# A change to a kernel

A Trainium2 kernel in raw Bass. Each change is traced through the code before it is run; then its result is given, and at the end why.

## The inputs

From the reference program:

~~~python
kernel_name = 'mk_adaln_d1_jaxref_r8_9651f8'
~~~

The reference program's inputs, by name, type and shape:

~~~text
L0_attn_x: float32 [16, 256, 128]
L0_attn_Wq: float32 [128, 128]
L0_attn_bq: float32 [128]
L0_attn_Wk: float32 [128, 128]
L0_attn_bk: float32 [128]
L0_attn_Wv: float32 [128, 128]
L0_attn_bv: float32 [128]
L0_attn_Wo: float32 [128, 128]
L0_attn_bo: float32 [128]
L0_attn_W1: float32 [128, 512]
L0_attn_b1: float32 [512]
L0_attn_W2: float32 [512, 128]
L0_attn_b2: float32 [128]
L0_attn_g1: float32 [128]
L0_attn_beta1: float32 [128]
L0_attn_g2: float32 [128]
L0_attn_beta2: float32 [128]
L0_ffn_W_r: float32 [128, 128]
L0_ffn_W_k: float32 [128, 128]
L0_ffn_W_v: float32 [128, 128]
L0_ffn_mu_r: float32 [128]
L0_ffn_mu_k: float32 [128]
L0_c: float32 [16, 128]
L0_wmod: float32 [128, 768]
~~~

## The kernel

This version passes the check below. Parts that the changes do not touch are left out, as marked.

~~~python
from contextlib import ExitStack
import numpy as np
import concourse.bass as bass
from concourse import mybir
F32 = mybir.dt.float32
BF16 = mybir.dt.bfloat16
ALU = mybir.AluOpType
ACT = mybir.ActivationFunctionType
S, L, D = 16, 256, 128
NC = L // 128
H, DH = 16, 8
FF = 4
# ... lines 13 to 19 stand in the diff
R_W, K_W = range(2)
BV_PARTS = ((0, 2), (2, 8), (8, 16))
GM_PARTS = ((0, 2), (2, 6), (6, 11), (11, 16))
LAST = S - 1
def build(nc, a, out, scratch):
    with ExitStack() as ctx:
        def sb(name, shape, dt=F32):
            return ctx.enter_context(nc.sbuf_tensor(name, shape, dt))
        def sem(name):
            return ctx.enter_context(nc.semaphore(name))
        banks = [ctx.enter_context(nc.psum_tensor(f"bank{i}", [128, 512], F32)) for i in range(8)]
# ... lines 31 to 33 left out
        w1, w2 = w12[:, 0, :], w12[:, 1, :].rearrange("p (f d) -> p f d", f=FF)
        mix_w = sb("mix_w", [128, 3, D])
# ... lines 36 to 40 left out
        headmask = sb("headmask", [128, H, DH])
# ... lines 42 to 68 left out
        n1 = [sb(f"n1_{p}", [128, NC, D]) for p in range(2)]
# ... lines 70 to 78 left out
        ksum = a_sb[:, D:D + 1]
        kv_raw = sb("kv_raw", [128, D])
        kvs = sb("kvs", [128, D + H])
        den = sb("den", [128, NC, H])
        rden = sb("rden", [128, NC, H])
        att = sb("att", [128, NC, D])
        attT = sb("attT", [128, L])
        ny = sb("ny", [128, NC, D])
        x1T = sb("x1T", [128, L])
# ... lines 88 to 94 stand in the diff
        tanh_r = sb("tanh_r", [128, NC, D])
        relu_k = sb("relu_k", [128, L])
        ksqT = sb("ksqT", [128, L])
        wv_gate = [sb(f"wv_gate{p}", [128, D]) for p in range(4)]
        prod = sb("prod", [128, NC, D])
        out_sb = [sb(f"out_sb{p}", [128, NC, D]) for p in range(2)]
        xb_last = sb("xb_last", [128, NC, D])
# ... lines 102 to 112 stand in the diff
        rstd = {n: sb(f"rstd_{n}", [128, NC]) for n in NORMS}
        x_in = [sem(f"x_in{i}") for i in range(3)]
        cols_loaded, kq_loaded = sem("cols_loaded"), sem("kq_loaded")
        wmod_loaded = [sem(f"wmod_loaded{i}") for i in range(2)]
        wvo_loaded, w12_loaded, mix_loaded = map(sem, ("wvo_loaded", "w12_loaded", "mix_loaded"))
        bv_loaded, bias_loaded, bv_stored, rows_stored = map(sem, ("bv_loaded", "bias_loaded", "bv_stored", "rows_stored"))
        bv_in = [sem(f"bv_in{i}") for i in range(len(BV_PARTS))]
        gm_in = [sem(f"gm_in{i}") for i in range(len(GM_PARTS))]
        stored = [sem(f"stored{p}") for p in range(2)]
        stored_last = [sem(f"stored_last{c}") for c in range(NC)]
        const_pool, const_dve = sem("const_pool"), sem("const_dve")
        tanh_c_ok, silu_ok = sem("tanh_c_ok"), sem("silu_ok")
        warm_ok, gates_turned, rows_ok = sem("warm_ok"), sem("gates_turned"), sem("rows_ok")
        cols_mm, bv_mm, bias_mm, b1_mm = map(sem, ("cols_mm", "bv_mm", "bias_mm", "b1_mm"))
        bq_ok, b1_ok = sem("bq_ok"), sem("b1_ok")
        parts, cols_ok, bv_ok = sem("parts"), sem("cols_ok"), sem("bv_ok")
        gate_ok, shift_cols = sem("gate_ok"), sem("shift_cols")
        (hT_mm, u_mm, x1T_mm, v_mm, k_mm, q_mm, attT_mm, w1a_mm, w1b_mm, h2T_mm, y_mm, aks_mm, z_mm, r_mm,
         kk_mm, kv_mm) = map(sem, ("hT_mm u_mm x1T_mm v_mm k_mm q_mm attT_mm w1a_mm w1b_mm h2T_mm y_mm aks_mm "
                                   "z_mm r_mm kk_mm kv_mm").split())
        (hT_ok, x1T_ok, expk_ok, expq_ok, attT_ok, hida_ok, hidb_ok, keep_ok, a_ok, tanh_ok, reluk_ok, ksq_ok) = map(
            sem, ("hT_ok x1T_ok expk_ok expq_ok attT_ok hida_ok hidb_ok keep_ok a_ok tanh_ok reluk_ok "
                 "ksq_ok").split())
        (n1_ok, ny_ok, n3_ok, k_ok, q_ok, wvm_ok, kvr_ok, den_ok, rden_ok, att_ok, z1_ok, x2_ok, mix_ok,
         prod_ok) = map(sem, ("n1_ok ny_ok n3_ok k_ok q_ok wvm_ok kvr_ok den_ok rden_ok att_ok z1_ok x2_ok mix_ok "
# ... lines 138 to 144 stand in the diff
                "x2_last n3_last z_last h2T_last kk_last r_last v_last h2_ok relu_last_ok ksq_last_ok tanh_last_ok "
                "prod_last_ok out_last_ok").split())
        s16_ok, kv_ok, xb_ok, wvg_ok, out_ok, pair_ok = map(sem, "s16_ok kv_ok xb_ok wvg_ok out_ok pair_ok".split())
        vare_ok = {n: sem(f"vare_ok_{n}") for n in NORMS}
        rstd_ok = {n: sem(f"rstd_ok_{n}") for n in NORMS}
        x_dram = a["x"].rearrange("s (c p) d -> p (s c) d", p=128)
        out_dram = out.rearrange("s (c p) d -> s p c d", p=128)
        def chunked(bank):
            return bank[:, 0:NC * D].rearrange("p (c d) -> p c d", c=NC)
# ... lines 154 to 156 left out
        def live(s):
            return 0 <= s < S
# ... lines 159 to 166 left out
        def need(eng, signal, count, most=S):
            count = min(count, most)
            if count > 0:
                eng.wait_ge(signal, count)
        block = ctx.enter_context(nc.Block())
        @block.sync
        def _(sp):
# ... lines 174 to 182 left out
            def load_bv(i):
                first, end = BV_PARTS[i]
                sp.dma_start(bv_row[:, first:end, :],
                             scratch["bv"][first:end, :].unsqueeze(0).broadcast_to([128, end - first, D])).then_inc(bv_in[i], 16)
            def load_gm(i):
                first, end = GM_PARTS[i]
# ... lines 189 to 211 left out
        def _(act):
# ... lines 213 to 220 left out
            def mod_col(kind, s):
                return modT[:, kind, s:s + 1]
            def keep_first(s):
                nc.scalar.activation(keepT[:, :, 0:1], modT[:, FIRST:FIRST + 2, s:s + 1], ACT.Copy)
            def keep(i, s):
                nc.scalar.activation(keepT[:, i, 1:L], banks[2][:, 0:L - 1], ACT.Identity, scale=mod_col(KEEP + i, s),
                                     bias=mod_col(SB, s)).then_inc((keep_ok, keepk_ok)[i], 1)
            def step(t):
                sa, sb_, sd, sc = t, t - 1, t - 2, t - 4
                if live(t):
                    need(act, y_mm, sa - 1)
                    need(act, hT_mm, sa + 1)
                    nc.scalar.activation(hT[t % 2][:, :], banks[0][:, 0:L], ACT.Identity, scale=mod_col(CA, sa),
                                         bias=mod_col(SABO, sa)).then_inc(hT_ok, 1)
                if live(t - 2):
                    need(act, x1T_mm, sd + 1)
                    nc.scalar.activation(x1T[:, :], banks[7][:, 0:L], ACT.Identity, scale=cols[:, G1:G1 + 1],
                                         bias=beta1_b2[:, :]).then_inc(x1T_ok, 1)
# ... lines 239 to 246 left out
                if live(t):
# ... lines 248 to 254 left out
                    nc.scalar.activation(relu_q[:, :], banks[5][:, 0:L], ACT.Relu, bias=bq_col[:, :]).then_inc(expq_ok, 1)
# ... lines 256 to 260 left out
                if live(t - 1):
                    need(act, attT_mm, sb_ + 1)
                    nc.scalar.activation(attT[:, :], banks[0][:, 0:L], ACT.Copy).then_inc(attT_ok, 1)
                if live(t - 2):
                    nc.scalar.activation(hid[:, 1, :], banks[7][:, L:2 * L], ACT.Relu, bias=b1_cols[:, 1:2]).then_inc(hida_ok, 1)
                if live(t - 2):
                    need(act, w1b_mm, sd + 1)
                    for f in range(2, FF):
                        last = nc.scalar.activation(hid[:, f, :], hidden_bank(t)[:, (f - 2) * L:(f - 1) * L], ACT.Relu,
                                                    bias=b1_cols[:, f:f + 1])
                    last.then_inc(hidb_ok, 1)
                if live(t):
                    act.wait_ge(wvo_loaded, 16)
                    need(act, kv_mm, sa)
                    nc.scalar.activation(wv_mod[:, :], wv, ACT.Copy, scale=mod_col(CA, sa)).then_inc(wvm_ok, 1)
                    need(act, aks_mm, sa + 1)
                    nc.scalar.activation(a_sb[:, :], banks[3][:, 0:D + 1], ACT.Copy).then_inc(a_ok, 1)
                if live(t - 4):
                    need(act, kk_mm, sc + 1)
                    nc.scalar.activation(relu_k[:, :], banks[0][:, 0:L], ACT.Relu).then_inc(reluk_ok, 1)
                    need(act, reluk_ok, sc + 1)
                    nc.scalar.activation(ksqT[:, :], relu_k[:, :], ACT.Square).then_inc(ksq_ok, 1)
                    need(act, prod_ok, sc)
                    need(act, r_mm, sc + 1)
                    nc.scalar.activation(tanh_r[:, :, :], chunked(banks[4]), ACT.Tanh, scale=0.5).then_inc(tanh_ok, 1)
# ... lines 286 to 289 left out
            steps(step)
            def squared_relu(bank, relu, square, part, relu_signal, signal, count):
                nc.scalar.activation(relu[:, part], bank[:, part], ACT.Relu).then_inc(relu_signal, 1)
                act.wait_ge(relu_signal, count)
# ... lines 294 to 328 stand in the diff
                                     scale=mod_col(CB, LAST), bias=mod_col(SB, LAST)).then_inc(h2_ok[1], 1)
            def squared_relu_of_last(c):
                act.wait_ge(kk_last[c], 1)
                squared_relu(banks[(0, 2)[c]], relu_last, ksq_last, (c0, c1)[c], relu_last_ok[c], ksq_last_ok[c], 1)
            def tanh_of_last(c):
                act.wait_ge(r_last[c], 1)
                nc.scalar.activation(tanh_last[:, c, :], banks[(4, 1)[c]][:, c * D:(c + 1) * D], ACT.Tanh,
                                     scale=0.5).then_inc(tanh_last_ok[c], 1)
            h2_of_last(0)
# ... lines 338 to 348 stand in the diff
            act.wait_ge(out_last_ok[1], 1)
            act.dma_start(out_dram[LAST, :, 1, :], out_last[:, 1, :]).then_inc(stored_last[1], 16)
        @block.gpsimd
        def _(pool):
            nc.gpsimd.memset(ident[:, :], 0.0).then_inc(const_pool, 1)
            nc.gpsimd.memset(headmask[:, :, :], 1.0).then_inc(const_pool, 1)
# ... lines 355 to 357 left out
            nc.gpsimd.affine_select(out=headmask[:, :, :], in_=headmask[:, :, :], compare_op=ALU.is_ge, fill=0.0,
                                    base=0, pattern=[[-DH, H], [0, DH]], channel_multiplier=1).then_inc(const_pool, 1)
            pool.wait_ge(const_pool, 4)
            nc.gpsimd.affine_select(out=headmask[:, :, :], in_=headmask[:, :, :], compare_op=ALU.is_ge, fill=0.0,
                                    base=DH - 1, pattern=[[DH, H], [0, DH]], channel_multiplier=-1).then_inc(const_pool, 1)
            pool.dma_start(bv_in_rows[:, :], a["bv"].rearrange("(a d) -> a d", a=1).broadcast_to([S, D])).then_inc(bv_loaded, 16)
            pool.wait_ge(const_dve, 5)
            def norm_scale(name, count):
                need(pool, mv_ok[name], count)
                nc.gpsimd.tensor_tensor(vare[name][:, :], mv[name][:, :, 1], eps[:, :], ALU.add).then_inc(vare_ok[name], 1)
                need(pool, vare_ok[name], count)
                nc.gpsimd.tensor_tensor(rstd[name][:, :], vare[name][:, :], power[:, :], ALU.pow).then_inc(rstd_ok[name], 1)
            norm_scale("n1", 1)
            def gate_weights(s):
                need(pool, v_mm, s - 3)
                pool.wait_ge(gm_in[part_of(GM_PARTS, s)], 16)
                nc.gpsimd.tensor_tensor(gate_tile(s)[:, :], wvT, gm_rows[:, s, GATE_ROW, :], ALU.mult).then_inc(wvg_ok, 1)
            def x_plus_shift(s, tile):
                pool.wait_ge(gm_in[part_of(GM_PARTS, s)], 16)
                nc.gpsimd.tensor_tensor(tile[:, :, :], x_all[:, NC * s:NC * (s + 1), :],
                                        gm_rows[:, s, GB_ROW:GB_ROW + 1, :].broadcast_to([128, NC, D]),
                                        ALU.add).then_inc(xb_ok, 1)
# ... lines 380 to 386 stand in the diff
                    norm_scale("n1", sa + 2)
                if live(t - 4):
# ... lines 389 to 446 stand in the diff
        def _(dve):
            nc.vector.memset(warm[:, :], 1.0).then_inc(warm_ok, 1)
            nc.vector.memset(ones[:, :], 1.0).then_inc(const_dve, 1)
            nc.vector.memset(neg1[:, :], -1.0).then_inc(const_dve, 1)
# ... lines 451 to 456 left out
            def norm_stats(name, source):
                for c in range(NC):
                    ins = nc.vector.bn_stats(stats[name][:, c, :], source(c))
                ins.then_inc(stats_ok[name], 1)
            def norm_mv(name, count=None):
                if count is not None:
                    dve.wait_ge(const_dve, 1)
                    need(dve, stats_ok[name], count)
                for c in range(NC):
                    ins = nc.vector.bn_aggr(mv[name][:, c, :], stats[name][:, c, :])
                ins.then_inc(mv_ok[name], 1)
            def normalise(name, dest, source, count, signal):
                need(dve, rstd_ok[name], count)
                for c in range(NC):
                    last = nc.vector.tensor_scalar(dest[:, c, :], source(c), mv[name][:, c, 0:1], rstd[name][:, c:c + 1],
                                                   ALU.subtract, ALU.mult)
                last.then_inc(signal, 1)
            def gate_columns():
# ... lines 475 to 481 left out
                nc.vector.scalar_tensor_tensor(gates[:, :, :], gate_sign[:, :, :], -1.0, gate_size[:, :, :], ALU.add,
                                               ALU.mult).then_inc(gate_ok, 1)
# ... lines 484 to 486 left out
                nc.vector.tensor_scalar(gate_cols[:, GATE_ROW, :], gates[:, 1, :], 0.5, None, ALU.mult).then_inc(gate_ok, 1)
# ... lines 488 to 498 left out
            nc.vector.tensor_scalar(part_mask[:, 1:2], ident[0:3, 2:3], -1.0, None, ALU.mult).then_inc(parts, 1)
# ... lines 500 to 511 left out
            for i in range(2):
# ... lines 513 to 516 left out
                nc.vector.scalar_tensor_tensor(dest, high[i][:, :], part_mask[:, i:i + 1], source[:, :], ALU.mult,
                                               ALU.add).then_inc(parts, 1)
# ... lines 519 to 521 left out
            nc.vector.tensor_tensor(bv_rows[:, :], banks[3][0:S, 0:D], bv_in_rows[:, :], ALU.add).then_inc(bv_ok, 1)
            def second_columns():
                dve.wait_ge(cols_mm, 2)
                nc.vector.tensor_scalar(modT[:, CB, :], banks[2][:, 0:S], 1.0, None, ALU.add)
                nc.vector.tensor_copy(modT[:, SB, :], banks[2][:, S:2 * S]).then_inc(cols_ok, 1)
            def shift_columns():
                dve.wait_ge(cols_ok, 2)
                for i in range(2):
                    mu = cols[:, MU + i:MU + i + 1]
                    nc.vector.tensor_scalar(modT[:, FIRST + i, :], modT[:, SB, :], mu, None, ALU.mult)
                    last = nc.vector.tensor_scalar(modT[:, MOVE + i, :], modT[:, CB, :], mu, None, ALU.mult)
                last.then_inc(shift_cols, 1)
                dve.wait_ge(shift_cols, 1)
                nc.vector.tensor_tensor(modT[:, KEEP:KEEP + 2, :], modT[:, CB:CB + 1, :].broadcast_to([128, 2, S]),
                                        modT[:, MOVE:MOVE + 2, :], ALU.subtract).then_inc(shift_cols, 1)
# ... lines 537 to 543 stand in the diff
                dve.wait_ge(gm_in[part_of(GM_PARTS, s)], 16)
                for c in range(NC):
                    last = nc.vector.scalar_tensor_tensor(z1[:, c, :], z[:, c, :], mv["z"][:, c, 0:1],
                                                          gm_rows[:, s, G_ROW, :], ALU.subtract, ALU.mult)
# ... lines 548 to 558 stand in the diff
                sd, sc = t - 2, t - 4
                z = chunked(banks[6])
                if live(t - 2):
                    need(dve, z_mm, sd + 1)
                    norm_stats("z", lambda c: z[:, c, :])
                if live(t - 4):
                    gated(sc)
                if live(t - 2):
                    norm_mv("z", sd + 1)
            def gated(s):
# ... lines 569 to 571 left out
                nc.vector.scalar_tensor_tensor(prod[:, :, :], tanh_r[:, :, :], 1.0, chunked(banks[5]), ALU.add,
                                               ALU.mult).then_inc(prod_ok, 1)
            def mix_half(i, s):
                need(dve, (keep_ok, keepk_ok)[i], s + 1)
                nc.vector.scalar_tensor_tensor(mixT[:, i, :], banks[2][:, 0:L], modT[:, MOVE + i, s:s + 1],
                                               keepT[:, i, :], ALU.mult, ALU.add).then_inc((mix_ok, mixk_ok)[i], 1)
            def step(t):
                sa, sb_, sd, sp_, sc = t, t - 1, t - 2, t - 3, t - 4
# ... lines 580 to 586 stand in the diff
                    nc.vector.scalar_tensor_tensor(qT[:, :], exp_q[:, :], 1.0, relu_q[:, :], ALU.min,
                                                   ALU.add).then_inc(q_ok, 1)
                def attention():
                    need(dve, rden_ok, sb_ + 1)
                    for c in range(NC):
                        last = nc.vector.tensor_tensor(att[:, c, :].rearrange("p (h d) -> p h d", h=H),
                                                       u[:, c, 0:D].rearrange("p (h d) -> p h d", h=H),
                                                       rden[:, c, :].unsqueeze(2).broadcast_to([128, H, DH]), ALU.mult)
                    last.then_inc(att_ok, 1)
                y_first = t == S
# ... lines 597 to 607 left out
                if live(t - 1):
                    need(dve, u_mm, sb_ + 1)
                    nc.vector.tensor_scalar(den[:, :, :], u[:, :, D:D + H], EPS_ATTN, None, ALU.add).then_inc(den_ok, 1)
# ... lines 611 to 620 left out
                if live(t - 3):
                    centred(sp_)
# ... lines 623 to 625 left out
                    need(dve, expk_ok, sa + 1)
                    nc.vector.scalar_tensor_tensor(k_sb[:, :, :], exp_k[:, :, :], 1.0, chunked(banks[4]), ALU.min,
                                                   ALU.max).then_inc(k_ok, 1)
                if live(t - 3):
# ... lines 630 to 639 stand in the diff
                if live(t - 4) and not draining(t):
                    mix_half(K_W, sc)
                    mix_half(R_W, sc)
                if live(t - 3):
                    norm_mv("n3", sp_ + 1)
# ... lines 645 to 662 left out
                if live(t):
# ... lines 664 to 666 left out
                    nc.vector.scalar_tensor_tensor(kv_raw[:, :], bv_row[:, sa, :], ksum, banks[3][:, 0:D],
                                                   ALU.mult, ALU.add).then_inc(kvr_ok, 1)
                if live(t - 1) and not y_first:
                    normalise("ny", ny, lambda c: y[:, c, :], sb_ + 1, ny_ok)
                if t == 1:
                    dve.wait_ge(b1_mm, 1)
                    nc.vector.tensor_tensor(b1_cols[:, :], cols[:, B1:B1 + FF], banks[6][:, 0:FF], ALU.subtract).then_inc(b1_ok, 1)
                    shift_columns()
            steps(step)
            s13, s14 = LAST - 2, LAST - 1
            def stats_of(name, source, c):
                nc.vector.bn_stats(stats[name][:, c, :], source).then_inc(stats_ok[name], 1)
            def mv_of(name, c, count):
                dve.wait_ge(stats_ok[name], count)
                nc.vector.bn_aggr(mv[name][:, c, :], stats[name][:, c, :]).then_inc(mv_ok[name], 1)
            def vare_of(name, part, count):
                dve.wait_ge(mv_ok[name], count)
                nc.vector.tensor_scalar(vare[name][:, part], mv[name][:, part, 1], EPS_LN, None, ALU.add).then_inc(vare_last, 1)
            def z_of_last(c):
                return banks[(6, 1)[c]][:, c * D:(c + 1) * D]
            def z_norm_of_last(c):
                dve.wait_ge(z_last[c], 1)
                stats_of("z", z_of_last(c), c)
                mv_of("z", c, S + c)
                vare_of("z", slice(c, c + 1), S + c)
            def centred_last(c):
                nc.vector.scalar_tensor_tensor(z1[:, c, :], z_of_last(c), mv["z"][:, c, 0:1], gm_rows[:, LAST, G_ROW, :],
                                               ALU.subtract, ALU.mult).then_inc(z1_ok, 1)
            def middle_last(c):
                dve.wait_ge(xb_ok, S)
                dve.wait_ge(z1_ok, S + c)
                dve.wait_ge(rstd_ok["z"], S + c)
                nc.vector.scalar_tensor_tensor(x2_end[:, c, :], z1[:, c, :], rstd["z"][:, c:c + 1], xb_last[:, c, :],
# ... lines 700 to 712 stand in the diff
                dve.wait_ge(v_last[c], 1)
                nc.vector.scalar_tensor_tensor(prod_last[:, c, :], tanh_last[:, c, :], 1.0,
                                               banks[(5, 6)[c]][:, c * D:(c + 1) * D], ALU.add,
                                               ALU.mult).then_inc(prod_last_ok[c], 1)
            def out_of_last(c):
                dve.wait_ge(prod_last_ok[c], 1)
                nc.vector.tensor_tensor(out_last[:, c, :], x2_end[:, c, :], prod_last[:, c, :],
                                        ALU.add).then_inc(out_last_ok[c], 1)
            z = chunked(banks[6])
            dve.wait_ge(z_mm, LAST)
            norm_stats("z", lambda c: z[:, c, :])
# ... lines 724 to 749 stand in the diff
            gated_last(0)
            out_of_last(0)
            gated_last(1)
            out_of_last(1)
        @block.tensor
        def _(pe):
# ... lines 756 to 791 left out
            def transpose_in(bank, tile, signal):
                for c in range(NC):
                    last = nc.tensor.transpose(bank[:, c * 128:(c + 1) * 128], tile[:, c, :], ident[:, :])
                last.then_inc(signal, 1)
# ... lines 796 to 798 left out
            def feed_forward_out(f0, f1):
                for f in range(f0, f1):
                    for c in range(NC):
                        last = nc.tensor.matmul(banks[6][:, c * D:(c + 1) * D], hid[:, f, c * 128:(c + 1) * 128], w2[:, f, :],
                                                start=False, stop=(f == FF - 1 and c == NC - 1))
                return last
            def n3_transposes(t):
                sc = t - 4
# ... lines 807 to 809 left out
            def mix_products(t):
                sc = t - 4
                if live(t - 4):
                    if sc == 0:
                        pe.wait_ge(mix_loaded, 16)
                    need(pe, attT_ok, sc + 4)
                    need(pe, mixk_ok, sc + 1)
                    nc.tensor.matmul(banks[0][:, 0:L], wkT, mixT[:, 1, :], start=True, stop=True).then_inc(kk_mm, 1)
                    need(pe, mix_ok, sc + 1)
                    need(pe, k_ok, sc + 5)
                    for c in range(NC):
                        last = nc.tensor.matmul(banks[4][:, c * D:(c + 1) * D], mixT[:, 0, c * 128:(c + 1) * 128], wrT,
                                                start=True, stop=True)
                    last.then_inc(r_mm, 1)
            def step(t):
                sa, sb_, sd, sc = t, t - 1, t - 2, t - 4
                def hidden_product(f):
                    bank = hidden_bank(t) if f >= 2 else banks[7]
# ... lines 828 to 932 left out
                if live(t - 4):
                    need(pe, ksq_ok, sc + 1)
                    need(pe, wvg_ok, sc + 1)
                    need(pe, q_ok, sc + 5)
                    need(pe, prod_ok, sc)
                    for c in range(NC):
                        last = nc.tensor.matmul(banks[5][:, c * D:(c + 1) * D], ksqT[:, c * 128:(c + 1) * 128], gate_tile(sc)[:, :],
                                                start=True, stop=True)
                    last.then_inc(v_mm, 1)
# ... lines 942 to 964 stand in the diff
                nc.tensor.matmul(dest, x1T[:, tokens(c)], ident[:, :], start=True, stop=False, is_transpose=True)
                for f in range(FF):
                    if c == 0:
                        pe.wait_ge(hid_last, f + 1)
                    last = nc.tensor.matmul(dest, hid[:, f, tokens(c)], w2[:, f, :], start=False, stop=(f == FF - 1))
                last.then_inc(z_last[c], 1)
            def value_product(s):
                pe.wait_ge(ksq_ok, s + 1)
# ... lines 973 to 978 left out
            def key_product(bank, tile, first, count):
                nc.tensor.matmul(bank[:, first:first + count], mix_now[:, K_W, :], tile[:, 1 + first:1 + first + count],
                                 start=True, stop=False)
                return nc.tensor.matmul(bank[:, first:first + count], mix_prev[:, K_W, :], tile[:, first:first + count],
                                        start=False, stop=True)
            def receptance_product(bank, tile, c):
                nc.tensor.matmul(bank[:, c * D:(c + 1) * D], tile[:, 1 + c * 128:1 + (c + 1) * 128], mix_now[:, R_W, :],
                                 start=True, stop=False)
                return nc.tensor.matmul(bank[:, c * D:(c + 1) * D], tile[:, tokens(c)], mix_prev[:, R_W, :], start=False,
                                        stop=True)
            def transpose_last(c):
                pe.wait_ge(n3_last[c], 1)
                pe.wait_ge(hid_last, FF)
                nc.tensor.transpose(banks[(7, 3)[c]][:, 0:128], n3[:, c, :], ident[:, :]).then_inc(h2T_last[c], 1)
            def key_last(c):
                pe.wait_ge(h2_ok[1], c + 1)
                if c == 0:
                    pe.wait_ge(reluk_ok, LAST)
                else:
                    pe.wait_ge(h2_ok[0], 1)
                key_product(banks[(0, 2)[c]], h2[1], c * 128, 128).then_inc(kk_last[c], 1)
            def receptance_last(c):
                if c == 0:
                    pe.wait_ge(tanh_ok, LAST)
                else:
                    pe.wait_ge(z1_ok, S + 1)
                receptance_product(banks[(4, 1)[c]], h2[1], c).then_inc(r_last[c], 1)
            def value_last(c):
                pe.wait_ge(ksq_last_ok[c], 1)
                pe.wait_ge(wvg_ok, S)
                if c == 0:
# ... lines 1010 to 1034 stand in the diff
def kernel(**inputs):
    import concourse.bacc as bacc
    from concourse.bass_utils import run_bass_kernel_spmd
    nc = bacc.Bacc("TRN2", target_bir_lowering=False, num_devices=1)
    attn = {n: inputs[f"L0_attn_{n}"] for n in ("x", "Wq", "bq", "Wk", "bk", "Wv", "bv", "Wo", "bo", "W1", "b1", "W2", "b2",
# ... lines 1040 to 1065 left out
~~~

## The check

Each version is built for the chip and then run in the instruction-level simulator with its race detector on. The run must end, and the outputs must be finite and agree with the reference within bounds. A version can fail by a data race, a semaphore race, a deadlock, NaN or inf, wrong values, a read of memory that it has not written, or a refusal by the build. The simulator fills memory that was never written with NaN and refuses most reads of bytes that still belong to an earlier tile. The race detector takes semaphore waits and drains, with what follows from them, as order. Queue order serves between TensorE's matmuls and transposes, except in the row-tile case below; on another engine it does not order a compute instruction's write after an earlier compute instruction's read, whatever the distance. It also counts as data races, when nothing orders them, two engines on one PSUM bank and 32-partition quadrant, reads included; two matmuls from different row tiles of one tiling mode into one bank and quadrant; and two Pool instructions in which different Q7 cores both read or both write the same 16 partitions, the cores being counted from each operand's start partition. A wait on an engine's compute instruction covers its earlier compute instructions. Most reads of SBUF or PSUM bytes last written under another tensor's name are refused, padding included.

## Change 1, to the kernel above

~~~diff
--- before.py
+++ after.py
@@ -13,7 +13,7 @@
 EPS_ATTN = 1e-6
 EPS_LN = 1e-5
 WARM = 8
-MIX_AT = 8
+MIX_AT = 2
 G1, BETA1, MU, B1, BQ, B2, G2, BETA2, BO, COLS = (S + i for i in (0, 1, 2, 4, 8, 9, 10, 11, 12, 15))
 CA, CB, SA, SB, MOVE, KEEP, FIRST, SABO, KINDS = 0, 1, 2, 3, 4, 6, 8, 10, 11
 G_ROW, GB_ROW, GATE_ROW = range(3)
@@ -88,7 +88,7 @@
         hid = sb("hid", [128, FF, L])
         z1 = sb("z1", [128, NC, D])
         xb = sb("xb", [128, NC, D])
-        x2 = [sb(f"x2_{p}", [128, NC, D]) for p in range(2)]
+        x2 = [sb(f"x2_{p}", [128, NC, D]) for p in range(3)]
         n3 = sb("n3", [128, NC, D])
         keepT = sb("keepT", [128, 2, L])
         mixT = sb("mixT", [128, 2, L])
@@ -102,11 +102,11 @@
         x2_end = sb("x2_end", [128, NC, D])
         mix_now = sb("mix_now", [128, 2, D])
         mix_prev = sb("mix_prev", [128, 2, D])
-        h2 = [sb(f"h2_{p}", [128, 1 + L]) for p in range(2)]
+        h2 = [sb(f"h2_{p}", [128, 1 + L]) for p in range(3)]
         shift_n3 = sb("shift_n3", [128, NC])
         relu_last, ksq_last = sb("relu_last", [128, L]), sb("ksq_last", [128, L])
         tanh_last, prod_last, out_last = (sb(n, [128, NC, D]) for n in ("tanh_last", "prod_last", "out_last"))
-        NORMS = ("n1", "ny", "z", "n3")
+        NORMS = ("n1", "ny", "z", "n3", "end")
         stats = {n: sb(f"stats_{n}", [128, NC, 6]) for n in NORMS}
         mv = {n: sb(f"mv_{n}", [128, NC, 2]) for n in NORMS}
         vare = {n: sb(f"vare_{n}", [128, NC]) for n in NORMS}
@@ -138,7 +138,7 @@
                               "prod_ok").split())
         stats_ok = {n: sem(f"stats_ok_{n}") for n in NORMS}
         mv_ok = {n: sem(f"mv_ok_{n}") for n in NORMS}
-        mixk_ok, keepk_ok = sem("mixk_ok"), sem("keepk_ok")
+        mixk_ok, keepk_ok, h2_13_ok = sem("mixk_ok"), sem("keepk_ok"), sem("h2_13_ok")
         hid_last, vare_last, shift_ok, mixw_ok = map(sem, ("hid_last", "vare_last", "shift_ok", "mixw_ok"))
         x2_last, n3_last, z_last, h2T_last, kk_last, r_last, v_last, h2_ok, relu_last_ok, ksq_last_ok, tanh_last_ok, \
             prod_last_ok, out_last_ok = ([sem(f"{n}{c}") for c in range(NC)] for n in (
@@ -294,35 +294,36 @@
                 nc.scalar.activation(square[:, part], relu[:, part], ACT.Square).then_inc(signal, 1)
             s13, s14 = LAST - 2, LAST - 1
             whole, c0, c1 = slice(0, L), slice(0, 128), slice(128, L)
-            act.wait_ge(mix_ok, s13)
-            keep_first(s13)
             act.wait_ge(x1T_mm, S)
             nc.scalar.activation(x1T[:, :], banks[7][:, 0:L], ACT.Identity, scale=cols[:, G1:G1 + 1],
                                  bias=beta1_b2[:, :]).then_inc(x1T_ok, 1)
-            act.wait_ge(h2T_mm, s13 + 1)
-            keep(K_W, s13)
-            act.wait_ge(w1a_mm, S)
-            for f in range(FF):
-                if f == 2:
-                    act.wait_ge(w1b_mm, S)
+            def hidden_of_last(f):
                 bank = banks[3] if f >= 2 else banks[7]
                 nc.scalar.activation(hid[:, f, :], bank[:, f % 2 * L:(f % 2 + 1) * L], ACT.Relu,
                                      bias=b1_cols[:, f:f + 1]).then_inc(hid_last, 1)
-            act.wait_ge(mixk_ok, s13 + 1)
-            keep(R_W, s13)
+            def h2_of(s, tile, signal):
+                act.wait_ge(h2T_mm, s + 1)
+                nc.scalar.activation(tile[:, 1:1 + L], banks[2][:, 0:L], ACT.Identity, scale=mod_col(CB, s),
+                                     bias=mod_col(SB, s)).then_inc(signal, 1)
+            act.wait_ge(w1a_mm, S)
+            hidden_of_last(0)
+            hidden_of_last(1)
+            act.wait_ge(mixw_ok, 5)
+            h2_of(s13, h2[2], h2_13_ok)
+            act.wait_ge(w1b_mm, S)
+            hidden_of_last(2)
+            hidden_of_last(3)
+            act.wait_ge(kk_mm, s13 + 1)
+            squared_relu(banks[0], relu_k, ksqT, whole, reluk_ok, ksq_ok, s13 + 1)
             act.wait_ge(shift_ok, 1)
             for c in range(NC):
-                last = nc.scalar.activation(n3[:, c, :], x2[s14 % 2][:, c, :], ACT.Identity, scale=rstd["n3"][:, c:c + 1],
+                last = nc.scalar.activation(n3[:, c, :], x2[s14 % 3][:, c, :], ACT.Identity, scale=rstd["n3"][:, c:c + 1],
                                             bias=shift_n3[:, c:c + 1])
             last.then_inc(n3_ok, 1)
-            act.wait_ge(kk_mm, s13 + 1)
-            squared_relu(banks[0], relu_k, ksqT, whole, reluk_ok, ksq_ok, s13 + 1)
-            act.wait_ge(h2T_mm, s14 + 1)
-            nc.scalar.activation(h2[0][:, 1:1 + L], banks[2][:, 0:L], ACT.Identity, scale=mod_col(CB, s14),
-                                 bias=mod_col(SB, s14)).then_inc(h2_ok[0], 1)
             act.wait_ge(r_mm, s13 + 1)
             act.wait_ge(prod_ok, s13)
             nc.scalar.activation(tanh_r[:, :, :], chunked(banks[4]), ACT.Tanh, scale=0.5).then_inc(tanh_ok, 1)
+            h2_of(s14, h2[0], h2_ok[0])
             def h2_of_last(c):
                 act.wait_ge(h2T_last[c], 1)
                 nc.scalar.activation(h2[1][:, 1 + c * 128:1 + (c + 1) * 128], banks[(7, 3)[c]][:, 0:128], ACT.Identity,
@@ -338,11 +339,11 @@
             act.wait_ge(kk_mm, s14 + 1)
             act.wait_ge(v_mm, s13 + 1)
             squared_relu(banks[0], relu_k, ksqT, whole, reluk_ok, ksq_ok, s14 + 1)
-            h2_of_last(1)
+            squared_relu_of_last(0)
             act.wait_ge(r_mm, s14 + 1)
             act.wait_ge(prod_ok, s14)
             nc.scalar.activation(tanh_r[:, :, :], chunked(banks[4]), ACT.Tanh, scale=0.5).then_inc(tanh_ok, 1)
-            squared_relu_of_last(0)
+            h2_of_last(1)
             tanh_of_last(0)
             squared_relu_of_last(1)
             tanh_of_last(1)
@@ -380,7 +381,7 @@
             def take_out(s):
                 need(pool, stored[s % 2], 16 * (s // 2), 16 * S)
                 need(pool, prod_ok, s + 1)
-                nc.gpsimd.tensor_tensor(out_sb[s % 2][:, :, :], x2[s % 2][:, :, :], prod[:, :, :], ALU.add).then_inc(out_ok, 1)
+                nc.gpsimd.tensor_tensor(out_sb[s % 2][:, :, :], x2[s % 3][:, :, :], prod[:, :, :], ALU.add).then_inc(out_ok, 1)
             def step(t):
                 sa, sb_, sd, sp_, sc = t, t - 1, t - 2, t - 3, t - 4
                 if live(t + 1):
@@ -389,58 +390,60 @@
                     if sc == 0:
                         pool.wait_ge(mix_loaded, 16)
                     gate_weights(sc)
-                if t == S:
-                    x_plus_shift(LAST, xb_last)
-                    for s in range(LAST - 2, S):
-                        gate_weights(s)
                 if live(t):
                     need(pool, aks_mm, sa)
                     need(pool, k_ok, sa + 1)
                     nc.gpsimd.tensor_tensor(k_pair[:, :], k_sb[:, 0, :], k_sb[:, 1, :], ALU.add).then_inc(pair_ok, 1)
-                y_first = t == S
-                if y_first:
-                    norm_scale("ny", sb_ + 1)
-                if live(t - 3):
-                    norm_scale("n3", sp_ + 1)
-                if live(t):
-                    need(pool, a_ok, sa + 1)
-                    nc.gpsimd.tensor_tensor(kvs[:, D:D + H], headmask[:, :, 0], ksum.broadcast_to([128, H]),
-                                            ALU.mult).then_inc(s16_ok, 1)
-                if live(t - 1) and not y_first:
-                    norm_scale("ny", sb_ + 1)
-                if live(t):
-                    need(pool, kvr_ok, sa + 1)
-                    nc.gpsimd.tensor_tensor(kvs[:, 0:D], kv_raw[:, :], headmask[:, :, :].rearrange("p h d -> p (h d)"),
-                                            ALU.mult).then_inc(kv_ok, 1)
-                if live(t - 2):
-                    need(pool, x2_ok, sd)
-                    x_plus_shift(sd, xb)
-                    if t < S:
-                        norm_scale("z", sd + 1)
-                    else:
-                        tail_scale("z", slice(0, NC), 1)
-                if live(t - 4):
-                    take_out(sc)
                 if t == MIX_AT:
+                    pool.wait_ge(mix_loaded, 16)
+                    pool.wait_ge(cols_loaded, 16)
                     nc.gpsimd.tensor_tensor(mix_now[:, :, :], mix_w[:, 0:2, :],
                                             cols[:, MU:MU + 2].unsqueeze(2).broadcast_to([128, 2, D]),
                                             ALU.mult).then_inc(mixw_ok, 1)
                     pool.wait_ge(mixw_ok, 1)
                     nc.gpsimd.tensor_tensor(mix_prev[:, :, :], mix_w[:, 0:2, :], mix_now[:, :, :],
                                             ALU.subtract).then_inc(mixw_ok, 1)
-                    for i in range(2):
+                    for i in range(3):
                         nc.gpsimd.memset(h2[i][:, 0:1], 0.0).then_inc(mixw_ok, 1)
+                y_first = t == S
+                if y_first:
+                    norm_scale("ny", sb_ + 1)
+                if live(t - 3):
+                    norm_scale("n3", sp_ + 1)
+                if live(t):
+                    need(pool, a_ok, sa + 1)
+                    nc.gpsimd.tensor_tensor(kvs[:, D:D + H], headmask[:, :, 0], ksum.broadcast_to([128, H]),
+                                            ALU.mult).then_inc(s16_ok, 1)
+                if live(t - 1) and not y_first:
+                    norm_scale("ny", sb_ + 1)
+                if live(t):
+                    need(pool, kvr_ok, sa + 1)
+                    nc.gpsimd.tensor_tensor(kvs[:, 0:D], kv_raw[:, :], headmask[:, :, :].rearrange("p h d -> p (h d)"),
+                                            ALU.mult).then_inc(kv_ok, 1)
+                if live(t - 2):
+                    need(pool, x2_ok, sd)
+                    x_plus_shift(sd, xb)
+                    if t < S:
+                        norm_scale("z", sd + 1)
+                    else:
+                        x_plus_shift(LAST, xb_last)
+                        gate_weights(LAST - 2)
+                        tail_scale("z", slice(0, NC), 1)
+                        gate_weights(LAST - 1)
+                        gate_weights(LAST)
+                if live(t - 4):
+                    take_out(sc)
             def tail_scale(name, part, count):
                 pool.wait_ge(vare_last, count)
                 nc.gpsimd.tensor_tensor(rstd[name][:, part], vare[name][:, part], power[:, part],
                                         ALU.pow).then_inc(rstd_ok[name], 1)
             steps(step)
             first, second = slice(0, 1), slice(1, 2)
-            tail_scale("n3", slice(0, NC), 2)
-            tail_scale("z", first, 3)
-            tail_scale("z", second, 4)
-            tail_scale("n3", first, 5)
-            tail_scale("n3", second, 6)
+            tail_scale("z", first, 2)
+            tail_scale("n3", slice(0, NC), 3)
+            tail_scale("end", first, 4)
+            tail_scale("z", second, 5)
+            tail_scale("end", second, 6)
             take_out(LAST - 2)
             take_out(LAST - 1)
         @block.vector
@@ -537,7 +540,7 @@
             def take_n3(t):
                 sp_ = t - 3
                 need(dve, h2T_mm, sp_)
-                normalise("n3", n3, lambda c: x2[(t - 3) % 2][:, c, :], sp_ + 1, n3_ok)
+                normalise("n3", n3, lambda c: x2[(t - 3) % 3][:, c, :], sp_ + 1, n3_ok)
             def centred(s):
                 z = chunked(banks[6])
                 need(dve, mv_ok["z"], s + 1)
@@ -548,11 +551,11 @@
                 last.then_inc(z1_ok, 1)
             def middle(s):
                 need(dve, xb_ok, s + 1)
-                need(dve, out_ok, s - 1)
+                need(dve, out_ok, s - 2)
                 need(dve, z1_ok, s + 1)
                 need(dve, rstd_ok["z"], s + 1)
                 for c in range(NC):
-                    last = nc.vector.scalar_tensor_tensor(x2[s % 2][:, c, :], z1[:, c, :], rstd["z"][:, c:c + 1],
+                    last = nc.vector.scalar_tensor_tensor(x2[s % 3][:, c, :], z1[:, c, :], rstd["z"][:, c:c + 1],
                                                           xb[:, c, :], ALU.mult, ALU.add)
                 last.then_inc(x2_ok, 1)
             def step_end(t):
@@ -580,7 +583,7 @@
                 u = banks[1][:, 0:NC * (D + H)].rearrange("p (c e) -> p c e", c=NC)
                 y = chunked(banks[1])
                 z = chunked(banks[6])
-                x2_p = x2[(t - 3) % 2]
+                x2_p = x2[(t - 3) % 3]
                 step_end(t - 1)
                 def q_elu():
                     need(dve, expq_ok, sa + 1)
@@ -630,10 +633,9 @@
                     middle(sp_)
                     if y_first:
                         y_stats()
+                        norm_mv("ny", sb_ + 1)
                     need(dve, x2_ok, sp_ + 1)
                     norm_stats("n3", lambda c: x2_p[:, c, :])
-                    if y_first:
-                        norm_mv("ny", sb_ + 1)
                 if t == 1:
                     second_columns()
                     gate_columns()
@@ -700,13 +702,13 @@
                                                ALU.mult, ALU.add).then_inc(x2_last[c], 1)
             def n3_norm_of_last(c):
                 dve.wait_ge(x2_last[c], 1)
-                stats_of("n3", x2_end[:, c, :], c)
-                mv_of("n3", c, S + c)
-                vare_of("n3", slice(c, c + 1), S + c)
+                stats_of("end", x2_end[:, c, :], c)
+                mv_of("end", c, 1 + c)
+                vare_of("end", slice(c, c + 1), 1 + c)
             def n3_of_last(c):
                 dve.wait_ge(h2T_mm, S - 1)
-                dve.wait_ge(rstd_ok["n3"], S + c)
-                nc.vector.tensor_scalar(n3[:, c, :], x2_end[:, c, :], mv["n3"][:, c, 0:1], rstd["n3"][:, c:c + 1],
+                dve.wait_ge(rstd_ok["end"], 1 + c)
+                nc.vector.tensor_scalar(n3[:, c, :], x2_end[:, c, :], mv["end"][:, c, 0:1], rstd["end"][:, c:c + 1],
                                         ALU.subtract, ALU.mult).then_inc(n3_last[c], 1)
             def gated_last(c):
                 dve.wait_ge(tanh_last_ok[c], 1)
@@ -724,26 +726,23 @@
             norm_mv("z", LAST)
             vare_of("z", slice(0, NC), LAST)
             centred(s14)
-            mix_half(K_W, s13)
             middle(s14)
+            z_norm_of_last(0)
+            centred_last(0)
             dve.wait_ge(x2_ok, LAST)
-            norm_stats("n3", lambda c: x2[s14 % 2][:, c, :])
+            norm_stats("n3", lambda c: x2[s14 % 3][:, c, :])
+            middle_last(0)
             norm_mv("n3", LAST)
             vare_of("n3", slice(0, NC), LAST)
-            z_norm_of_last(0)
-            mix_half(R_W, s13)
+            n3_norm_of_last(0)
             dve.wait_ge(rstd_ok["n3"], LAST)
             nc.vector.scalar_tensor_tensor(shift_n3[:, :], mv["n3"][:, :, 0], -1.0, rstd["n3"][:, :], ALU.mult,
                                            ALU.mult).then_inc(shift_ok, 1)
-            centred_last(0)
             z_norm_of_last(1)
-            middle_last(0)
-            dve.wait_ge(n3_ok, LAST)
-            n3_norm_of_last(0)
             centred_last(1)
+            n3_of_last(0)
             middle_last(1)
             n3_norm_of_last(1)
-            n3_of_last(0)
             gated(s13)
             n3_of_last(1)
             gated(s14)
@@ -942,23 +941,27 @@
                 if live(t - 2):
                     if draining(t):
                         need(pe, hidb_ok, sd + 1)
-                    feed_forward_out(2, FF).then_inc(z_mm, 1)
+                        feed_forward_out(2, 3)
+                        pe.wait_ge(ny_ok, S)
+                        transpose_in(banks[7], ny, x1T_mm)
+                        feed_forward_out(3, FF).then_inc(z_mm, 1)
+                    else:
+                        feed_forward_out(2, FF).then_inc(z_mm, 1)
             steps(step)
             s13, s14 = LAST - 2, LAST - 1
             def tokens(c):
                 return slice(c * 128, (c + 1) * 128)
-            pe.wait_ge(ny_ok, S)
-            pe.wait_ge(hida_ok, LAST)
-            transpose_in(banks[7], ny, x1T_mm)
+            def hidden_of_last(f):
+                bank = banks[3] if f >= 2 else banks[7]
+                return nc.tensor.matmul(bank[:, f % 2 * L:(f % 2 + 1) * L], w1[:, f * 128:(f + 1) * 128], x1T[:, :],
+                                        start=True, stop=True)
+            pe.wait_ge(x1T_ok, S)
+            hidden_of_last(0)
+            hidden_of_last(1).then_inc(w1a_mm, 1)
             n3_transposes(s13 + 4)
-            pe.wait_ge(x1T_ok, S)
             pe.wait_ge(hidb_ok, LAST)
-            for f in range(FF):
-                bank = banks[3] if f >= 2 else banks[7]
-                last = nc.tensor.matmul(bank[:, f % 2 * L:(f % 2 + 1) * L], w1[:, f * 128:(f + 1) * 128], x1T[:, :],
-                                        start=True, stop=True)
-                if f % 2 == 1:
-                    last.then_inc((w1a_mm, w1b_mm)[f // 2], 1)
+            hidden_of_last(2)
+            hidden_of_last(3).then_inc(w1b_mm, 1)
             pe.wait_ge(z1_ok, LAST)
             for c in range(NC):
                 dest = banks[(6, 1)[c]][:, c * D:(c + 1) * D]
@@ -1010,25 +1013,30 @@
                     pe.wait_ge(prod_ok, LAST)
                 nc.tensor.matmul(banks[(5, 6)[c]][:, c * D:(c + 1) * D], ksq_last[:, tokens(c)], gate_tile(LAST)[:, :],
                                  start=True, stop=True).then_inc(v_last[c], 1)
-            mix_products(s13 + 4)
+            pe.wait_ge(h2_13_ok, 1)
+            pe.wait_ge(mixw_ok, 5)
+            pe.wait_ge(reluk_ok, s13)
+            key_product(banks[0], h2[2], 0, L).then_inc(kk_mm, 1)
+            pe.wait_ge(tanh_ok, s13)
+            for c in range(NC):
+                last = receptance_product(banks[4], h2[2], c)
+            last.then_inc(r_mm, 1)
             pe.wait_ge(n3_ok, LAST)
-            pe.wait_ge(mix_ok, s13 + 1)
             transpose_in(banks[2], n3, h2T_mm)
             value_product(s13)
+            transpose_last(0)
             pe.wait_ge(h2_ok[0], 1)
-            pe.wait_ge(mixw_ok, 4)
             pe.wait_ge(reluk_ok, s13 + 1)
             key_product(banks[0], h2[0], 0, L).then_inc(kk_mm, 1)
-            transpose_last(0)
+            key_last(0)
             pe.wait_ge(tanh_ok, s13 + 1)
             for c in range(NC):
                 last = receptance_product(banks[4], h2[0], c)
             last.then_inc(r_mm, 1)
             transpose_last(1)
-            key_last(0)
             value_product(s14)
+            receptance_last(0)
             key_last(1)
-            receptance_last(0)
             value_last(0)
             receptance_last(1)
             value_last(1)
~~~

### Trace

1. Hunks in order.
 - `MIX_AT` 8→2.
 - `x2` two→three buffers, `h2` two→three, `NORMS` gains "end"; new semaphore `h2_13_ok`.
 - ScalarE tail: `keep_first`/`keep` for s13 go; `h2_of(s13, h2[2], h2_13_ok)` comes; hid, squared_relu, n3, tanh and h2_of(s14) are reordered; `squared_relu_of_last(0)` and `h2_of_last(1)` swap.
 - Pool: `take_out` uses `x2[s % 3]`; the mix block moves and gains waits; xb_last and gate weights move; tail_scale counts change.
 - VectorE: `s % 3`, `out_ok` s-2, ny mv order, "end" norms, tail order.
 - TensorE: feed_forward_out splits at t=17 around the ny transposes; hidden products, s13 products and the tail are reordered.

2. `x2` with three slots. `middle(s)` writes `x2[s % 3]`, last used by sample s-3. `take_out(s-3)` makes `out_ok` reach s-2, and the wait is `need(dve, out_ok, s - 2)`. At s=3 the wait is 1, so take_out(0) is done; at s=14 it is 12, take_out(11). The other readers of slot s-3 are VectorE's stats and n3. Those precede x2's take_out causally, through n3, h2T, kk, ksq, v, prod. The s14 slot is 2, also read by ScalarE's n3 for s14, after shift_ok. No later writer exists, since LAST uses `x2_end`. This closes.

3. Pool at t=2: `pool.wait_ge(mix_loaded, 16)`. Could the mix DMA be issued behind something depending on step 2? The sp lines are left out. mix_w was needed at t=4 by `gate_weights`, and the loads are presumably early; nothing printed shows a dependency. `mix_w` is [128,3,D], and its slot 2 is not touched by mix_now. `mixw_ok` totals 2+3 = 5, and both waiters ask for 5, the full count. The Pool instruction reading mix_now follows a wait on mixw_ok 1, which is mix_now's own increment. The memsets of `h2[i][:, 0:1]` come before ScalarE's writes of columns 1..L, so they are disjoint. key_product reads column 0 and waits mixw_ok 5. Closed.

4. Pool at t=S=16. `norm_scale("ny", 16)` at t=16 needs VectorE's mv_ok["ny"] 16. In step(16) VectorE runs y_stats then norm_mv("ny") before n3 stats for s13. First `middle(13)` needs xb_ok 14 and rstd z 14, both given in Pool's step 15 (sd=13), then y_stats needs y_mm. Fine. `live(t - 2)` at t=16: sd=14, `need(pool, x2_ok, 14)`; middle(13) gives x2_ok 14 in step 16 of VectorE. x_plus_shift(14, xb) makes xb_ok 15; x_plus_shift(15, xb_last) makes 16. middle(14) waits xb_ok 15, middle_last waits `xb_ok, S` = 16. In order.

5. Gate weights: gate_tile has four buffers (`wv_gate{p}` over 4). gate_weights(13) needs v_mm 10, 14 needs 11, 15 needs 12. At t=16, gate_weights(12) ran earlier in the step. gate_weights(15) waits v_mm 12, i.e. value of sample 11, TensorE step 15. tail_scale("z") precedes 14 and 15 and waits `vare_last` 1; does VectorE's vare 1 depend on later Pool work? vare_of("z") follows z_mm 15, which TensorE issues at its step 16. Before it, TensorE's step 16 has kk, r, v for sample 12, needing wvg_ok 13 (given), and prod_ok 12, and `ny_ok` 16. VectorE's ny normalise follows rstd ny 16 from Pool, given early. Then Pool's take_out(12) at t=16 follows tail_scale; does VectorE need out_ok before vare 1? `middle(14)` needs out_ok 12 = take_out(11), from Pool step 15. It passes before too. With vare_of before middle(14), no cycle.

6. `draining(t)` is in a left-out line. `steps(step)` runs to some end; z_mm for sd=14 happens at t=16, where `live(t-2)`. The new code waits `ny_ok, S` there; the old tail waited ny_ok after step. If draining covered t=15 as well, ny_ok 16 would deadlock and x1T_mm would count twice; `x1T_mm` S would then also be wrong. The mix line `live(t - 4) and not draining(t)` fits both. VectorE's "y_first = t == S" and the tail's s13 at t=17 imply steps run through t=16, so draining(t) plausibly is t>=S. The old tail ran s13 via `n3_transposes(s13 + 4)`, which is t=17, consistent with 0..16. MixHalf at t=16 for sc=12: with draining(16) VectorE places it elsewhere in left-out lines. Not decided against.

7. transpose_in(banks[7], ny, x1T_mm) inside step 16: bank 7 holds hidden f0,f1 of s14, read by ScalarE into hid[0], hid[1]. The removed `pe.wait_ge(hida_ok, LAST)` guarded that. Now the preceding wait is `need(pe, hidb_ok, sd + 1)` = 15. hidb_ok is incremented by the ScalarE f=3 activation, after the hida one in ScalarE order, and a wait on an engine's compute instruction covers its earlier compute instructions. Closed. feed_forward_out(2,3) then transposes then (3,FF): the accumulation is in bank 6, the transposes in bank 7, so flags do not mix.

8. hidden_of_last(0,1) write bank 7 after `x1T_ok, S`, which covers ScalarE's read of bank 7. ScalarE x1T overwrites x1T with readers w1 of s14 and z's transposes; it waits x1T_mm 16, and TensorE's order puts those reads earlier. Closed. f2,f3 write bank 3 after hidb_ok 15; is bank 3's other reader (a_sb, kv_raw) earlier? kvr of sample 15 comes before att, ny. Closed.

9. hid writes by ScalarE in the tail: hid[0] after w1a_mm 16, on TensorE after feed_forward_out(3,FF). hid[3] likewise. Closed.

10. Bank 2: n3_transposes(17) writes it after, among omitted lines, its n3 wait; who read it last? Sample 12's mix halves and keeps. The omitted waits held in the old order, where TensorE ran it at the same place. h2_of(13) waits h2T_mm 14 and reads bank 2 into h2[2]. transpose_in(banks[2], n3, h2T_mm) for s14: the removed wait was mix_ok s13+1; now `h2_13_ok, 1` stands earlier on TensorE. Closed. VectorE no longer touches bank 2 for s13.

11. ScalarE n3 for s14 writes n3, read by n3_transposes(13). ScalarE waited h2T_mm 14 in h2_of(13). n3's previous write by VectorE take_n3(13): ordered through h2T. Closed. `rstd["n3"]` and x2[14%3=2] are covered by shift_ok, after VectorE's x2_ok wait. n3_of_last(0) on VectorE writes n3[:,0] after h2T_mm 15: that needs ScalarE n3_ok 15, after shift_ok, issued earlier on VectorE. It needs kk_mm 14 via ScalarE order: TensorE's key_product(h2[2]) precedes; needs reluk_ok 13, fine; and before it TensorE's z-of-last needs z1_ok 15 and hid_last 4, given. Then `tanh_ok, 13`, given by step 16.

12. squared_relu(s13) writes ksqT: reader v of sample 12. ScalarE's old order also had this; v_mm 13 wait? Question: what orders ksqT's rewrite? kk_mm 14 is incremented on TensorE after value of 12 in step 16, and matmuls complete in order. Closed. relu_k is ScalarE's own: ksq_ok read by Square of 12, then Relu of 13 writes relu_k. kk_mm 14 requires TensorE after value 12, which waited ksq_ok 13. Closed. For s14, v_mm 14 is kept.

13. receptance_product into banks[4] with tanh_ok 13. Bank 4 also held k products for sample 15, read by VectorE k_sb: mix_products had `need(pe, k_ok, sc + 5)`, clamped to 16; v_of 12 in step 16 had q_ok 16 and r's k_ok 16. Closed. banks[0] had attT_ok 16, taken at sc=12's mix_products. Closed.

14. "end" norms: mv_of("end", c, 1+c) waits stats_ok 1+c; rstd_ok["end"] 1+c from tail_scale("end"). vare_last order on VectorE: z(1), z first(2), n3(3), end first(4), z second(5), end second(6); Pool's order is identical. `z_norm_of_last(0)` writes mv/stats "z" slot 0: readers of s14 mv z are `vare_of` and centred(14), of rstd z middle(14), earlier on VectorE. But VectorE's queue order does not order a write after an earlier read: stats["z"] read by bn_aggr; z_last[0] waits TensorE's `z1_ok, LAST`, covering centred and earlier. vare["z"] first is rewritten by VectorE while Pool reads it: rstd_ok z 15 awaited in middle(14). rstd["z"] first is rewritten by Pool after vare_last 2, read by middle(14): vare_of(2) follows middle(14), a covered wait. Closed.

15. z1: centred_last(0) writes z1[:,0,:], which middle(14) reads, same engine, only shortly before. Intermediate waits: z_norm_of_last(0) waits stats_ok z and mv_ok z of instructions issued after middle(14); those cover middle(14), being earlier on VectorE. Closed. centred_last(0) reads mv z[0], waited in vare_of. Second: z1[:,1,:] likewise. In middle_last(0), z1_ok 16; middle_last(1), z1_ok 17.

16. n3 mv: norm_mv("n3", LAST) has its stats_ok wait; VectorE rewriting mv["n3"] after take_n3(13)'s read: n3_ok 14 not awaited directly, but later self-waits (x2_ok 15) cover it. vare["n3"] old read by Pool norm_scale 14: rstd_ok awaited in take_n3. rstd["n3"] rewrite by Pool after vare_last 3 covers the read. Good.

17. x2_end stats: `x2_last[c]` waits stand. n3_of_last(0) writes n3[:,0] with n3's transposes of s14 done. transpose_last(0) into bank 7 waits hid_last 4; key_last(0) on bank 0 waits reluk_ok 15: ScalarE's squared_relu(s14) waits kk_mm 15, v_mm 14 — both earlier on TensorE. key_last(0) waits h2_ok[1] 1, from h2_of_last(0), printed before squared_relu(s14). TensorE value(13) needs ksq_ok 14. receptance(s14) needs tanh_ok 14, given before. ScalarE's squared_relu_of_last(0) needs kk_last[0], after key_last(0): no wait on later ScalarE. ScalarE tanh(s14): r_mm 15, prod_ok 14 from gated(13). VectorE reaches gated(13) after n3_norm_of_last(1); v_mm 14 precedes. h2_of_last(1) needs n3_of_last(1), transpose_last(1). transpose_last(1) into bank 3 after hid_last. key_last(1) writes bank 2: h2_ok[0] 1. receptance_last(0): bank 4, tanh_ok LAST, given before h2_of_last(1). receptance_last(1): z1_ok 17. No cycle.

18. Weighing: all queue cycles traced end. The riskiest new access is the early ny transpose into bank 7, closed by `need(pe, hidb_ok, sd + 1)`; the residue is the unseen `draining` and mix-load lines. The forecast is a pass.

Verdict before the run: it passes the check (chance of passing: 77 in 100).

### Result

The version passed the check.

## Why change 1 passed

A near version failed with a data race:

~~~text
RaceCondition: Single-core race (core 0)
READ(mix_w) without proper synchronization with prior op WRITE(mix_w) that updates mix_loaded to 16, but this READ only waited on mix_loaded >= 0. The prior op is SDMA packets on HWDGE queue of Activation (qActDynamicHW) engines 0,1,2,3,4,5,6,7,8,9,10,11,12,13,14,15 (#2 on engine 0).
Prior Instruction I-117 : ACT DMACopy out=[dt.float32@mix_w_set:[[384, 128], [1, 384]]] in=[dt.float32@in_mix_w_set:[[384, 128], [1, 384]]] queue=qActDynamicHW mode=Copy oob_is_err=True cce_op=AluOpType.bypass single_packet=False ant_dge_precooked=True  update:S[mix_loaded]+=16
[cut]
~~~

From that version to this one:

~~~diff
--- before.py
+++ after.py
@@ -107,5 +107,5 @@
         relu_last, ksq_last = sb("relu_last", [128, L]), sb("ksq_last", [128, L])
         tanh_last, prod_last, out_last = (sb(n, [128, NC, D]) for n in ("tanh_last", "prod_last", "out_last"))
-        NORMS = ("n1", "ny", "z", "n3")
+        NORMS = ("n1", "ny", "z", "n3", "end")
         stats = {n: sb(f"stats_{n}", [128, NC, 6]) for n in NORMS}
         mv = {n: sb(f"mv_{n}", [128, NC, 2]) for n in NORMS}
@@ -396,4 +396,6 @@
                     nc.gpsimd.tensor_tensor(k_pair[:, :], k_sb[:, 0, :], k_sb[:, 1, :], ALU.add).then_inc(pair_ok, 1)
                 if t == MIX_AT:
+                    pool.wait_ge(mix_loaded, 16)
+                    pool.wait_ge(cols_loaded, 16)
                     nc.gpsimd.tensor_tensor(mix_now[:, :, :], mix_w[:, 0:2, :],
                                             cols[:, MU:MU + 2].unsqueeze(2).broadcast_to([128, 2, D]),
@@ -440,7 +442,7 @@
             tail_scale("z", first, 2)
             tail_scale("n3", slice(0, NC), 3)
-            tail_scale("n3", first, 4)
+            tail_scale("end", first, 4)
             tail_scale("z", second, 5)
-            tail_scale("n3", second, 6)
+            tail_scale("end", second, 6)
             take_out(LAST - 2)
             take_out(LAST - 1)
@@ -701,11 +703,11 @@
             def n3_norm_of_last(c):
                 dve.wait_ge(x2_last[c], 1)
-                stats_of("n3", x2_end[:, c, :], c)
-                mv_of("n3", c, S + c)
-                vare_of("n3", slice(c, c + 1), S + c)
+                stats_of("end", x2_end[:, c, :], c)
+                mv_of("end", c, 1 + c)
+                vare_of("end", slice(c, c + 1), 1 + c)
             def n3_of_last(c):
                 dve.wait_ge(h2T_mm, S - 1)
-                dve.wait_ge(rstd_ok["n3"], S + c)
-                nc.vector.tensor_scalar(n3[:, c, :], x2_end[:, c, :], mv["n3"][:, c, 0:1], rstd["n3"][:, c:c + 1],
+                dve.wait_ge(rstd_ok["end"], 1 + c)
+                nc.vector.tensor_scalar(n3[:, c, :], x2_end[:, c, :], mv["end"][:, c, 0:1], rstd["end"][:, c:c + 1],
                                         ALU.subtract, ALU.mult).then_inc(n3_last[c], 1)
             def gated_last(c):
~~~

The easiest break is the early read of `mix_w`. In the passing kernel `MIX_AT` was 8, so Pool had already run `if sc == 0: pool.wait_ge(mix_loaded, 16)` at t=4, and that wait also covered the mix block. With `MIX_AT = 2` the multiply of `mix_w[:, 0:2, :]` comes two steps before it. The new line `pool.wait_ge(mix_loaded, 16)` takes over the protection, and `pool.wait_ge(cols_loaded, 16)` orders the read of `cols` in the same way.

The near version has no such waits inside `if t == MIX_AT:`. The message names the pair: a DMA on the Activation queue, I-117, writes `mix_w` and raises `mix_loaded` by 16, while the READ "only waited on mix_loaded >= 0". The cut message does not name the reading instruction; likely it is the first Pool multiply, which reads the tile at t=2. A version lacking only the `cols_loaded` wait is not shown.

The deciding rule is from the message and the Trainium skill's DMA page: a DMA's data has landed only once its semaphore has its full 16. The code supplies the wait for exactly that count. The simulator's pass settles nothing about the chip.

The trace in hindsight. The forecast was right. Step 3 met the deciding place but asked only whether the wait could hang; it never said that the wait orders the read of `mix_w`, and step 18 named bank 7 as the riskiest access.

Step 3 looked for this load among the left-out sp lines, while the message puts it on the Activation queue. False words: step 1, "at t=17", since the split stands under `live(t - 2)` and serves sd=14, the last `z_mm` that VectorE awaits with `dve.wait_ge(z_mm, LAST)`, which is t=16, as steps 6 and 7 say; step 10, "where TensorE ran it at the same place", since `n3_transposes(s13 + 4)` now follows `hidden_of_last(0)` and `hidden_of_last(1)`.

Steps 3 ("presumably early"), 6 (`draining`), 8 (`hidden_bank`) and 10 (`n3_transposes`) rested on left-out lines. The pass settles, for the simulator, that the load does not wait on Pool's t=2 and that `x1T_mm` does not miscount.

To carry over. When a block is moved to an earlier loop trip, list each DMA-loaded tile it reads and check that before the new place the same engine waits for that load's full semaphore count, or for an instruction that another engine issued after such a wait, because the old wait may stand in a later trip.
